# A change to a kernel

A Trainium2 kernel in Tile. Each change is traced through the code before it is run; then its result is given, and at the end why.

## The inputs

From the reference program:

~~~python
kernel_name = 'mk_decoder_postln_d1_seqx_r2_0d2d95'
~~~

The reference program's inputs, by name, type and shape:

~~~text
x: float32 [8, 512, 512]
ctx_1024: float32 [8, 512, 512]
mask_BxS2_bf1: bool [8, 512]
L0_attn_ln_w: float32 [512]
L0_attn_ln_b: float32 [512]
L0_attn_in_proj_w: float32 [512, 2048]
L0_attn_conv_w: float32 [1024, 4]
L0_attn_conv_b: float32 [1024]
L0_attn_x_proj_w: float32 [1024, 64]
L0_attn_dt_proj_w: float32 [32, 1024]
L0_attn_dt_proj_b: float32 [1024]
L0_attn_A_log: float32 [1024, 16]
L0_attn_D_param: float32 [1024]
L0_attn_out_proj_w: float32 [1024, 512]
L0_attn_res_scale: float32 [1]
L0_xattn_Wq: float32 [512, 512]
L0_xattn_bq: float32 [512]
L0_xattn_Wk: float32 [512, 512]
L0_xattn_bk: float32 [512]
L0_xattn_Wv: float32 [512, 512]
L0_xattn_bv: float32 [512]
L0_xattn_Wo: float32 [512, 512]
L0_xattn_bo: float32 [512]
L0_ffn_wg: float32 [32, 512]
L0_ffn_w1: float32 [32, 512, 512]
L0_ffn_w2: float32 [32, 512, 512]
L0_ffn_w3: float32 [32, 512, 512]
L0_ffn_sw1: float32 [512, 512]
L0_ffn_sw2: float32 [512, 512]
L0_ffn_sw3: float32 [512, 512]
~~~

## The kernel

This version passes the check below. Parts that the changes do not touch are left out, as marked.

~~~python
from contextlib import ExitStack
import concourse.bass as bass
import concourse.tile as tile
from concourse import mybir
from concourse.masks import make_identity
F32 = mybir.dt.float32
I32 = mybir.dt.int32
U8 = mybir.dt.uint8
AF = mybir.ActivationFunctionType
ALU = mybir.AluOpType
AX = mybir.AxisListType
PSUM = bass.MemoryType.PSUM
DRAM = bass.MemoryType.DRAM
P = 128
B, S, D = 8, 512, 512
DC = D // P
EPS = 1e-5
LN_EXP = "natural_log_exp_and_others"
DI = 1024
NST = 16
RANK = 32
CC = DI // P
T = 256
NT_ = T // P
NG = 4
HP = P // 2
NPB = 3
NH = 16
HD = 32
SC = S // P
E = 32
K = 4
G = 8
EG = E // G
LG = 4
N = B * S
CAP = int(1.25 * N * K / E)
SLOTS = E * CAP
CJ = CAP // P
HALF = CAP // 2
ROW = D + E + 1
def rsqrt(nc, pool, var, n, name):
    v = pool.tile([P, n], F32, tag=f"{name}v")
    nc.vector.tensor_scalar(v, var, EPS, None, ALU.add)
    r = pool.tile([P, n], F32, tag=f"{name}r")
    nc.scalar.activation(r, v, AF.Ln)
    nc.scalar.activation(r, r, AF.Exp, scale=-0.5)
    m = pool.tile([P, n], F32, tag=f"{name}m")
# ... lines 49 to 51 left out
    o = pool.tile([P, n], F32, tag=f"{name}o")
    nc.vector.tensor_tensor(o, r, m, ALU.mult)
    return o
def layernorm(nc, pool, tiles, outs, name):
    n = len(tiles)
    mv = pool.tile([P, n, 2], F32, tag=f"{name}mv")
    for j, t in enumerate(tiles):
        st = pool.tile([P, 6], F32, tag=f"{name}st")
        nc.vector.bn_stats(st, t)
        nc.vector.bn_aggr(mv[:, j, :], st)
    r = rsqrt(nc, pool, mv[:, :, 1], n, name)
    less = pool.tile([P, n], F32, tag=f"{name}less")
    nc.vector.scalar_tensor_tensor(less, mv[:, :, 0], -1.0, r, ALU.mult, ALU.mult)
    for j, (t, o) in enumerate(zip(tiles, outs)):
        nc.scalar.activation(o, t, AF.Identity, bias=less[:, j : j + 1], scale=r[:, j : j + 1])
def layers(ctx, tc, a, x1d, filld, based, xbuf):
    nc = tc.nc
    cp = ctx.enter_context(tc.tile_pool(name="l_const", bufs=1))
    sm = ctx.enter_context(tc.tile_pool(name="l_small", bufs=2))
    gm = ctx.enter_context(tc.tile_pool(name="l_gate", bufs=1))
    p1 = ctx.enter_context(tc.tile_pool(name="l_p1", bufs=1))
    p2 = ctx.enter_context(tc.tile_pool(name="l_p2", bufs=2))
    p3 = ctx.enter_context(tc.tile_pool(name="l_p3", bufs=2))
    bcp = ctx.enter_context(tc.tile_pool(name="l_bc", bufs=4))
    dp = ctx.enter_context(tc.tile_pool(name="l_dram", bufs=2, space=DRAM))
    psm = ctx.enter_context(tc.tile_pool(name="l_psm", bufs=2, space=PSUM))
    psy = ctx.enter_context(tc.tile_pool(name="l_psy", bufs=1, space=PSUM))
    pss = ctx.enter_context(tc.tile_pool(name="l_pss", bufs=2, space=PSUM))
    pso = ctx.enter_context(tc.tile_pool(name="l_pso", bufs=1, space=PSUM))
    ident = cp.tile([P, P], F32, name="l_ident")
    make_identity(nc, ident)
    twice = cp.tile([P, HP], F32, name="l_twice")
    nc.vector.tensor_tensor(twice, ident[:, 0:HP], ident[:, HP:P], ALU.add)
    def const(name, shape, src):
        t = cp.tile(shape, F32, name=f"l_{name}")
        nc.sync.dma_start(t, src)
        return t
    def rows(w):
        return w.rearrange("(c p) f -> p c f", p=P)
    lnw = const("lnw", [P, DC], a["ln_w"])
    lnb = const("lnb", [P, DC], a["ln_b"])
    cw = const("cw", [P, CC, 4], rows(a["conv_w"]))
# ... lines 94 to 97 left out
    dpar = const("dpar", [P, CC], a["D_param"])
    rs = const("rs", [P, 1], a["res_scale"].partition_broadcast(P))
    aneg = cp.tile([P, CC, 2, NST // NG, NG // 2], F32, name="l_aneg")
# ... lines 101 to 110 left out
    conv_tail = cp.tile([P, CC, 3], F32, name="l_conv_tail")
    state = cp.tile([P, CC, NST // NG, NG], F32, name="l_state")
    nothing = cp.tile([P, NG, 1], F32, name="l_nothing")
    nc.gpsimd.memset(nothing, 0.0)
    das = [cp.tile([P, NG, T + 1], F32, name=f"l_da{i}") for i in range(2)]
# ... lines 116 to 121 left out
    bo = const("bo", [P, D], a["bo"].partition_broadcast(P))
    wg = const("wg", [P, DC, E], rows(a["wg"]))
    ones = cp.tile([P, P], F32, name="l_ones")
    nc.gpsimd.memset(ones, 1.0)
    before = cp.tile([P, P], F32, name="l_before")
# ... lines 127 to 129 left out
    lower = cp.tile([P, G, G], F32, name="l_lower")
# ... lines 131 to 139 left out
    early = cp.tile([P, SC, E], F32, name="l_early")
# ... lines 141 to 143 left out
    first = cp.tile([P, SC, E], F32, name="l_first")
    nc.gpsimd.iota(
        first, pattern=[[0, SC], [CAP, E]], base=-SLOTS, channel_multiplier=0, allow_small_or_imprecise_dtypes=True
    )
    taken = cp.tile([P, SC + 1, E], F32, name="l_taken")
    nc.gpsimd.memset(taken, 0.0)
    qas, kas = [], []
    for i in range(NPB):
        qas.append(cp.tile([P, S], F32, name=f"l_qa{i}"))
        kas.append(cp.tile([P, S], F32, name=f"l_ka{i}"))
# ... lines 154 to 156 left out
    va = cp.tile([P, SC, NH // 2, 3 * HD], F32, name="l_va")
    nc.gpsimd.memset(va[:, :, :, HD : 2 * HD], 1.0)
    mu8 = p3.tile([P, D], F32, tag="row", name="mu8").bitcast(U8)[0:B, 0:S]
    nc.sync.dma_start(mu8, a["mask"])
    fl = p3.tile([P, D], F32, tag="row", name="fl")
    nc.vector.tensor_copy(fl[0:B, :], mu8)
    nc.vector.tensor_scalar(fl[0:B, :], fl[0:B, :], -1.0, 1e8, ALU.add, ALU.mult)
    nc.sync.dma_start(filld, fl[0:B, :])
    def big(tag, name):
        return p1.tile([P, SC * (ROW if tag == "s1" else D)], F32, tag=tag, name=name)
    def quad(tag, name):
        return big(tag, name)[:, 0 : DC * S].rearrange("p (c t) -> p c t", c=DC)
    zero = big("s3", "zero")[:, 0:ROW]
    nc.gpsimd.memset(zero, 0.0)
    nc.gpsimd.iota(zero.bitcast(I32)[:, D + E :], pattern=[[0, 1]], base=N, channel_multiplier=1)
    nc.sync.dma_start(based[N : N + P, :], zero[:, 0:D])
    def clear(e):
        nc.sync.dma_start(
            xbuf[e * CAP : (e + 1) * CAP, :].rearrange("(j p) d -> p j d", p=P),
            zero.unsqueeze(1).to_broadcast([P, CJ, ROW]),
        )
    def pieces():
        w_in, w_out = rows(a["in_proj_w"]), rows(a["out_proj_w"])
        xs = [w_in[:, :, 2 * q * P : 2 * (q + 1) * P] for q in range(CC // 2)]
        zs = [w_in[:, :, DI + 2 * q * P : DI + 2 * (q + 1) * P] for q in range(CC // 2)]
        outs = [w_out[:, 2 * q : 2 * q + 2, :] for q in range(CC // 2)]
        n = B * (S // T)
        order = list(xs)
        for i in range(n):
            order += (outs if i else []) + zs + (xs if i + 1 < n else [])
        order += outs
        got = None
        for src in order + [None]:
            nxt = None
            if src is not None:
                nxt = p2.tile([P, 4 * 2 * P], F32, tag="wm", name="wm").rearrange(
                    "p (c f) -> p c f", c=src.shape[1]
                )
                nc.sync.dma_start(nxt, src)
            if got is not None:
                yield got
            got = nxt
    piece = pieces()
    def load_x(b, t, f):
        f["xt"] = xt = p1.tile([P, NT_, D], F32, tag="xt", name="xt")
        nc.sync.dma_start(xt, a["x"][b, t * T : (t + 1) * T, :].rearrange("(j p) d -> p j d", p=P))
    def norm_x(f):
        xt = f["xt"]
        xs = [xt[:, j, :] for j in range(NT_)]
        layernorm(nc, sm, xs, xs, "ln1")
    def flip_x(q, f):
        if q == 0:
            f["xnT"], f["xs"] = p1.tile([P, DC, T], F32, tag="xnT", name="xnT"), {}
        xn, xnT = f["xt"], f["xnT"]
        ps = psm.tile([P, 2, T], F32, tag="mm", name="ps_t")
        for i in range(2):
            dc = 2 * q + i
            for j in range(NT_):
                nc.tensor.transpose(ps[:, i, j * P : (j + 1) * P], xn[:, j, dc * P : (dc + 1) * P], ident)
        def scaled():
            for i in range(2):
                dc = 2 * q + i
                nc.scalar.activation(
                    xnT[:, dc, :], ps[:, i, :], AF.Identity, bias=lnb[:, dc : dc + 1], scale=lnw[:, dc : dc + 1]
                )
        return scaled
    def project(f, name):
        w = next(piece)
        ps = psm.tile([P, 2, T], F32, tag="mm", name=name)
        for i in range(2):
            for dc in range(DC):
                nc.tensor.matmul(
                    ps[:, i, :],
                    w[:, dc, i * P : (i + 1) * P],
                    f["xnT"][:, dc, :],
                    start=(dc == 0),
                    stop=(dc == DC - 1),
                )
        return ps
    def convolve(t, q, f):
        c0 = 2 * q
        ps = project(f, "ps_x")
        def first_tap():
            xp = p1.tile([P, 2, T + 3], F32, tag="xp", name="xp")
            if t == 0:
                nc.gpsimd.memset(xp[:, :, 0:3], 0.0)
            else:
                nc.gpsimd.tensor_copy(xp[:, :, 0:3], conv_tail[:, c0 : c0 + 2, :])
            nc.scalar.copy(xp[:, :, 3:], ps)
            if t < S // T - 1:
                nc.gpsimd.tensor_copy(conv_tail[:, c0 : c0 + 2, :], xp[:, :, T : T + 3])
            f["xs"][q] = xs = p2.tile([P, 2, T], F32, tag="xs", name="xs", bufs=6)
            for i in range(2):
                c = c0 + i
                nc.scalar.activation(
                    xs[:, i, :], xp[:, i, 0:T], AF.Identity, bias=cb[:, c : c + 1], scale=cw[:, c, 0:1]
                )
            def other_taps():
                for i in range(2):
                    acc = xs[:, i, :]
                    for k in range(1, 4):
                        nc.vector.scalar_tensor_tensor(
                            acc, xp[:, i, k : k + T], cw[:, c0 + i, k : k + 1], acc, ALU.mult, ALU.add
                        )
            return other_taps
        return first_tap
    def gate_x(q, f):
        if q == 0:
            f["zs"] = p1.tile([P, CC, T], F32, tag="zs", name="zs")
        ps = project(f, "ps_z")
        return lambda: nc.scalar.copy(f["zs"][:, 2 * q : 2 * q + 2, :], ps) and None
    def silu(*tiles):
        for v in tiles:
            tc.keep_in_program_order(nc.scalar.activation(v, v, AF.Silu))
        tc.keep_in_program_order(nc.scalar.preload_act_table_set(LN_EXP))
    def x_proj(f):
        psd = psm.tile([P, 2, T], F32, tag="mm", name="ps_d")
        for c in range(CC):
            nc.tensor.matmul(
                psd[0:64, 0, :], w_x[:, c, :], f["xs"][c // 2][:, c % 2, :], start=(c == 0), stop=(c == CC - 1)
            )
        def spill():
            f["xd"] = xd = p1.tile([64, T], F32, tag="xd", name="xd")
            nc.scalar.copy(xd, psd[0:64, 0, :])
            f["scr"] = scr = dp.tile([2 * NST, T], F32, tag="scr", name="scr")
            nc.sync.dma_start(scr, xd[RANK : RANK + 2 * NST, :])
        return spill
    def bcast(f, g):
        got = []
        for r0 in (g * NG, NST + g * NG):
            t = bcp.tile([P, NG // 2, T], F32, tag="bc", name="bc")
            for r in range(2):
                n0 = r0 + r * NG // 2
                nc.sync.dma_start(
                    t[r * HP : (r + 1) * HP], f["scr"][n0 : n0 + NG // 2, :].partition_broadcast(HP)
                )
            got.append(t.unsqueeze(1).to_broadcast([P, 2, NG // 2, T]))
        return got
    def prepare(q, f):
        ps = psm.tile([P, 2, T], F32, tag="mm", name="ps_dt")
        for i in range(2):
            c = 2 * q + i
            nc.tensor.matmul(
                ps[:, i, :], w_dt[:, c * P : (c + 1) * P], f["xd"][0:RANK, :], start=True, stop=True
            )
        def exponentials():
            u = p1.tile([P, 2, T], F32, tag="u", name="u")
            dt = p1.tile([P, 2, T], F32, tag="dt", name="dt")
            for i in range(2):
                c = 2 * q + i
                nc.scalar.activation(u[:, i, :], ps[:, i, :], AF.Abs, bias=b_dt[:, c : c + 1])
                nc.scalar.activation(dt[:, i, :], ps[:, i, :], AF.Relu, bias=b_dt[:, c : c + 1])
            nc.scalar.activation(u, u, AF.Exp, scale=-1.0)
            l = p1.tile([P, 2, T], F32, tag="l", name="l")
            nc.scalar.activation(l, u, AF.Ln, bias=1.0)
            w = dtx = p1.tile([P, 2, T], F32, tag="dtx", name="dtx")
            nc.scalar.activation(w, u, AF.Identity, bias=1.0)
            def both():
                nc.vector.scalar_tensor_tensor(w, w, -1.0, u, ALU.add, ALU.subtract)
                nc.vector.tensor_tensor(l, l, w, ALU.subtract)
                nc.vector.tensor_tensor(dt, dt, l, ALU.add)
                nc.vector.tensor_tensor(dtx, dt, f["xs"][q], ALU.mult)
                for i in range(2):
                    c = 2 * q + i
                    nc.scalar.activation(
                        f["xs"][q][:, i, :], f["xs"][q][:, i, :], AF.Identity, scale=dpar[:, c : c + 1]
                    )
                f["ready", q] = []
                for src in (dt, dtx):
                    to = p2.tile([P, 2, 2, T], F32, tag=f"both{len(f['ready', q])}", name="both")
                    for r in range(2):
                        for j in range(2):
                            nc.sync.dma_start(to[r * HP : (r + 1) * HP, :, j, :], src[j * HP : (j + 1) * HP])
                    f["ready", q].append(to)
            return both
        return exponentials
    def decays(c, g, dt, da):
        for n in range(NG):
            j, m = n // 2, n % 2
            nc.scalar.activation(da[:, n, 1:], dt[:, c % 2, j, :], AF.Exp, scale=aneg[:, c, j, g, m : m + 1])
    def carry(t, c, g):
        last = state[:, c, g].unsqueeze(2)
        h = p3.tile([P, NG, T + 1], F32, tag="h", name="h", bufs=4)
        nc.scalar.copy(h[:, :, 0:1], last if t else nothing)
        return h
    def scan(t, c, g, dtx, bc, da, h):
        steps = h.rearrange("p (j m) t -> p j m t", j=2)[:, :, :, 1:]
        nc.vector.tensor_tensor(
            steps, dtx[:, c % 2].unsqueeze(2).to_broadcast([P, 2, NG // 2, T]), bc[0], ALU.mult
        )
        flat = h.rearrange("p n t -> p (n t)")
        nc.vector.tensor_tensor_scan(flat, da.rearrange("p n t -> p (n t)"), flat, 0.0, ALU.mult, ALU.add)
        if t < S // T - 1:
            nc.vector.tensor_copy(state[:, c, g].unsqueeze(2), h[:, :, T : T + 1])
    def collect(c, g, h, bc, py, f):
        if g == 0:
            for j in range(2):
                nc.tensor.matmul(
                    py[j * HP : (j + 1) * HP, c % 2, :],
                    ident[:, j * HP : (j + 1) * HP],
                    f["xs"][c // 2][:, c % 2, :],
                    start=(c % 2 == 0),
                    stop=False,
                )
        steps = h.rearrange("p (j m) t -> p j m t", j=2)[:, :, :, 1:]
        nc.vector.tensor_tensor(steps, steps, bc[1], ALU.mult)
        for m in range(NG // 2):
            for j in range(2):
                s = (g, m, c % 2)
                nc.tensor.matmul(
                    py[j * HP : (j + 1) * HP, c % 2, :],
                    twice,
                    h[:, j * 2 + m, 1:],
# ... lines 370 to 372 left out
    def gated(q, f, py):
        f["xs"].pop(q)
        pair = f["zs"][:, 2 * q : 2 * q + 2, :]
        nc.vector.tensor_tensor(pair, pair, py, ALU.mult)
    def twice_x(b, t, f):
        f["o"] = o = p1.tile([P, NT_, D], F32, tag="xt", name="o")
        nc.sync.dma_start(o, a["x"][b, t * T : (t + 1) * T, :].rearrange("(j p) d -> p j d", p=P))
        nc.scalar.mul(o, o, 2.0)
    def back(half, b, t, f):
        if half == 0:
            f["po"] = [psm.tile([P, D], F32, tag="mm", name="po") for j in range(NT_)]
        yg, o, pos = f["zs"], f["o"], f["po"]
        for q in range(half * CC // 4, (half + 1) * CC // 4):
            w = next(piece)
            for j in range(NT_):
                for i in range(2):
                    c = 2 * q + i
                    nc.tensor.matmul(
                        pos[j], yg[:, c, j * P : (j + 1) * P], w[:, i, :], start=(c == 0), stop=(c == CC - 1)
                    )
        if half == 0:
            return
        def norm():
            outs = [o[:, j, :] for j in range(NT_)]
            for j in range(NT_):
                nc.vector.scalar_tensor_tensor(outs[j], pos[j], rs, outs[j], ALU.mult, ALU.add)
            layernorm(nc, sm, outs, outs, "ln2")
            r0 = b * S + t * T
            nc.sync.dma_start(x1d[r0 : r0 + T, :].rearrange("(j p) d -> p j d", p=P), o)
        return norm
    loaded = {}
    def load(name):
        loaded[name] = w = p2.tile([P, DC, D], F32, tag="wa", name="wa")
        nc.sync.dma_start(w, rows(a[name]))
    def new(shape, name):
        return gm.tile([P, SC, *shape], F32, tag=name, name=name)
    def wide(t, shape):
        return t.to_broadcast([P, SC, *shape])
    def pick(b, x2t, x2T, st):
        pl = psm.tile([P, SC, E], F32, tag="mm", name="ps_l")
        for j in range(SC):
            for dc in range(DC):
                nc.tensor.matmul(
                    pl[:, j, :], x2T[:, dc, j * P : (j + 1) * P], wg[:, dc, :], start=(dc == 0), stop=(dc == DC - 1)
                )
        return lambda: choose(b, x2t, pl, st)
    def choose(b, x2t, pl, st):
        m1 = new([1], "g_m1")
        nc.vector.tensor_reduce(m1, pl, AX.X, ALU.max)
        sc = new([E], "g_sc")
        nc.vector.tensor_tensor(sc, pl, wide(m1, [E]), ALU.subtract)
        nc.scalar.activation(sc, sc, AF.Exp)
        nc.vector.tensor_reduce(m1, sc, AX.X, ALU.add)
        nc.vector.reciprocal(m1, m1)
        nc.vector.tensor_tensor(sc, sc, wide(m1, [E]), ALU.mult)
        gs = new([G], "g_gs")
        nc.vector.tensor_reduce(gs.unsqueeze(3), sc.rearrange("p j (g e) -> p j g e", g=G), AX.X, ALU.max)
        rank = new([G], "g_rank")
        square = [P, SC, G, G]
        other = gs.unsqueeze(2).to_broadcast(square)
        own = gs.unsqueeze(3).to_broadcast(square)
        eq = gm.tile(square, F32, tag="g_eq", name="g_eq")
        nc.vector.tensor_tensor(eq, other, own, ALU.is_equal)
        nc.vector.tensor_tensor(eq, eq, lower.unsqueeze(1).to_broadcast(square), ALU.mult)
        gt = gm.tile(square, F32, tag="g_gt", name="g_gt")
        nc.vector.tensor_tensor(gt, other, own, ALU.is_gt)
        nc.vector.tensor_tensor(gt, gt, eq, ALU.add)
        nc.vector.tensor_reduce(rank.unsqueeze(3), gt, AX.X, ALU.add)
        nc.vector.tensor_scalar(rank, rank, float(LG), None, ALU.is_lt)
        kept = rank.unsqueeze(3).to_broadcast([P, SC, G, EG])
        work = new([E], "g_work")
        w4 = work.rearrange("p j (g e) -> p j g e", g=G)
        nc.vector.tensor_tensor(w4, sc.rearrange("p j (g e) -> p j g e", g=G), kept, ALU.mult)
        nc.vector.tensor_scalar(rank, rank, -1.0, None, ALU.add)
        nc.vector.tensor_tensor(w4, w4, kept, ALU.add)
        picked = []
        w = new([K], "g_w")
        for k in range(K):
            nc.vector.tensor_reduce(w[:, :, k : k + 1], work, AX.X, ALU.max)
            oh = gm.tile([P, SC, E], F32, tag=f"g_oh{k}", name="g_oh")
            nc.vector.tensor_tensor(
                oh, work, wide(w[:, :, k : k + 1], [E]), ALU.is_equal
            )
            nc.vector.tensor_tensor(oh, oh, early, ALU.mult)
            m2 = new([1], "g_m2")
            nc.vector.tensor_reduce(m2, oh, AX.X, ALU.max)
# ... lines 459 to 476 left out
    def place(picked, any_, st):
        flat = any_.rearrange("p j e -> p (j e)")
        pbn = psm.tile([P, 2, SC * E], F32, tag="mm", name="ps_b")
        pb, pn = pbn[:, 0, :], pbn[:, 1, :]
        nc.tensor.matmul(pb, before, flat, start=True, stop=True)
        nc.tensor.matmul(pn, ones, flat, start=True, stop=True)
        return lambda: locate(picked, pb, pn, st)
    def locate(picked, pb, pn, st):
        for j in range(SC):
            nc.vector.tensor_tensor(taken[:, j + 1, :], taken[:, j, :], pn[:, j * E : (j + 1) * E], ALU.add)
        pos = new([E], "g_sc")
# ... lines 488 to 499 left out
        st["dest"] = dest = gm.tile([P, SC, K], I32, tag="g_dest", name="dest")
        nc.vector.tensor_scalar(dest, ds_, float(SLOTS), None, ALU.add)
    def send(j, st):
        for k in range(K):
            put = nc.gpsimd.indirect_dma_start(
                out=xbuf,
                out_offset=bass.IndirectOffsetOnAxis(ap=st["dest"][:, j, k : k + 1], axis=0),
                in_=st["x2t"][:, j, :],
                in_offset=None,
                bounds_check=SLOTS - 1,
                oob_is_err=False,
            )
            tc.declare_no_dep(put.ins, group="slots", reason="other slots")
            tc.add_to_no_dep_group("slots", put.ins)
    def units(b):
        st = {}
        todo = []
        def unit(weight):
            return lambda fn: todo.append((weight, fn, False))
        @unit(0)
        def _():
            load("Wv")
            st["cT"] = cT = quad("s2", "cT")
            nc.sync.dma_start(cT, rows(a["ctx"][b]))
            st["mk"] = mk = p1.tile([P, S], U8, tag="mk", name="mk")
            nc.sync.dma_start(mk, a["mask"][b : b + 1, :].to_broadcast([P, S]))
            st["x1T"] = quad("s1", "x1T")
        def fetch(j):
            st["xr", j] = xr = p2.tile([P, D], F32, tag="xr", name="xr")
            nc.sync.dma_start(xr, x1d[b * S + j * P : b * S + (j + 1) * P, :])
        def flip(j):
            xr = st.pop(("xr", j))
            if j + 1 < SC:
                fetch(j + 1)
            ps = psm.tile([P, DC, P], F32, tag="mm", name="ps_tr")
            for dc in range(DC):
                nc.tensor.transpose(ps[:, dc, :], xr[:, dc * P : (dc + 1) * P], ident)
            return lambda: nc.scalar.copy(st["x1T"][:, :, j * P : (j + 1) * P], ps) and None
        def dense(lhs, rhs):
            ps = psm.tile([P, S], F32, tag="mm", name="ps_p")
            for dc in range(DC):
                nc.tensor.matmul(ps, lhs(dc), rhs(dc), start=(dc == 0), stop=(dc == DC - 1))
            return ps
        def values(pc):
            if pc == 0:
                load("Wk")
            w, cT = loaded["Wv"], st["cT"]
            ps = dense(lambda dc: cT[:, dc, pc * P : (pc + 1) * P], lambda dc: w[:, dc, :])
            return lambda: nc.scalar.copy(
                va[:, pc].rearrange("p i (j d) -> p i j d", d=HD)[:, :, 0:3:2, :],
                ps.rearrange("p (i j d) -> p i j d", j=2, d=HD),
            ) and None
        def keys(oc):
            if oc == 0:
                load("Wq")
                st["kT"] = quad("s4", "kT")
            w, cT = loaded["Wk"], st["cT"]
            ps = dense(lambda dc: w[:, dc, oc * P : (oc + 1) * P], lambda dc: cT[:, dc, :])
            return lambda: nc.vector.scalar_tensor_tensor(
                st["kT"][:, oc, :], ps, bk[:, oc : oc + 1], st["mk"], ALU.add, ALU.mult
            ) and None
        def queries(oc):
            if oc == 0:
                load("Wo")
                st["qT"] = quad("s3", "qT")
            w, x1T = loaded["Wq"], st["x1T"]
            ps = dense(lambda dc: w[:, dc, oc * P : (oc + 1) * P], lambda dc: x1T[:, dc, :])
            return lambda: nc.scalar.activation(
                st["qT"][:, oc, :], ps, AF.Identity, bias=bq[:, oc : oc + 1], scale=HD**-0.5
            ) and None
        def spread(i):
            n = (b * NH // 2 + i) % NPB
            st[i] = qa, ka = qas[n], kas[n]
            for j in range(2):
                r0, r1 = (i % 2) * 2 * HD + j * HD, j * 2 * HD
                nc.sync.dma_start(qa[r1 : r1 + HD, :], st["qT"][r0 : r0 + HD, i // 2, :])
                nc.sync.dma_start(ka[r1 : r1 + HD, :], st["kT"][r0 : r0 + HD, i // 2, :])
                nc.sync.dma_start(ka[r1 + HD : r1 + HD + 1, :], filld[b : b + 1, :])
        def maximum(i, lt):
            qa, ka = st[i]
            if lt == 0:
                st["mx", i] = p2.tile([P, SC, 2], F32, tag="mx", name="mx")
            ps = pss.tile([P, 2, S], F32, tag="sc", name="ps_s")
            for j in range(2):
                r = slice(j * 2 * HD, j * 2 * HD + HD + 1)
                nc.tensor.matmul(ps[:, j, :], qa[r, lt * P : (lt + 1) * P], ka[r, :], start=True, stop=True)
            mx = st["mx", i]
            return lambda: nc.vector.tensor_reduce(mx[:, lt, :].unsqueeze(2), ps, AX.X, ALU.max) and None
        def negate(i):
            mx = st.pop(("mx", i))
            pm = psm.tile([P, S], F32, tag="mm", name="ps_m")
            for lt in range(SC):
                nc.tensor.transpose(pm[0:2, lt * P : (lt + 1) * P], mx[:, lt, :], ident)
            def put():
                nm = p3.tile([P, D], F32, tag="row", name="nm")
                nc.scalar.mul(nm[0:2, :], pm[0:2, :], -1.0)
                for j in range(2):
                    r0 = j * 2 * HD + HD + 1
                    nc.sync.dma_start(st[i][0][r0 : r0 + 1, :], nm[j : j + 1, :])
            return put
        def weigh(i, kc):
            qa, ka = st[i]
            ps = pss.tile([P, 2, S], F32, tag="sc", name="ps_t")
            for j in range(2):
                r = slice(j * 2 * HD, j * 2 * HD + HD + 2)
                nc.tensor.matmul(ps[:, j, :], ka[r, kc * P : (kc + 1) * P], qa[r, :], start=True, stop=True)
            def exponentials():
                st["eT", i, kc] = eT = p2.tile([P, 2, S], F32, tag="eT", name="eT")
                nc.scalar.activation(eT, ps, AF.Exp)
            return exponentials
        def gather(i, kc):
            if kc == 0:
                st["po"] = pso.tile([P, S], F32, tag="po", name="po")
# ... lines 613 to 625 left out
            def split():
                raw = p3.tile([P, D], F32, tag="row", name="raw")
                nc.scalar.copy(raw, po)
                if i % 2 == 0:
                    st["total"] = p1.tile([P, S], F32, tag="total", name="total")
                attT, total, oc = st["attT"], st["total"], i // 2
                for j in range(2):
                    r0, r1 = (0, HD) if j == 0 else (3 * HD, 2 * HD)
                    to = slice((i % 2) * 2 * HD + j * HD, (i % 2) * 2 * HD + (j + 1) * HD)
                    nc.sync.dma_start(attT[to, oc, :], raw[r0 : r0 + HD, :])
                    nc.sync.dma_start(total[to, :], raw[r1 : r1 + HD, :])
            return split
        def divide(oc):
            attT, total = st["attT"], st["total"]
            r = p3.tile([P, D], F32, tag="row", name="r")
            nc.scalar.activation(r, total, AF.Ln)
            nc.scalar.activation(r, r, AF.Exp, scale=-1.0)
            nc.vector.tensor_tensor(total, total, r, ALU.mult)
            nc.vector.scalar_tensor_tensor(total, total, -2.0, r, ALU.add, ALU.mult)
            nc.vector.scalar_tensor_tensor(
                attT[:, oc, :], attT[:, oc, :], -1.0, total, ALU.mult, ALU.mult
            )
        def output(lt):
            if lt == 0:
                st["x2t"] = big("s1", "x2t").rearrange("p (j r) -> p j r", j=SC)
                st["x2"] = [st["x2t"][:, j, 0:D] for j in range(SC)]
            xr = st.pop(("xr", lt))
            if lt + 1 < SC:
                fetch(lt + 1)
            w, attT = loaded["Wo"], st["attT"]
            pp = dense(lambda dc: attT[:, dc, lt * P : (lt + 1) * P], lambda dc: w[:, dc, :])
            def add_up():
                nc.vector.tensor_tensor(xr, pp, xr, ALU.add)
                nc.vector.tensor_tensor(st["x2"][lt], xr, bo, ALU.add)
                if lt == SC - 1:
                    layernorm(nc, sm, st["x2"], st["x2"], "ln3")
            return add_up
        def flip2(j):
            if j == 0:
                load("sw3")
                st["x2T"] = quad("s4", "x2T")
            ps = psm.tile([P, DC, P], F32, tag="mm", name="ps_tr")
            for dc in range(DC):
                nc.tensor.transpose(ps[:, dc, :], st["x2"][j][:, dc * P : (dc + 1) * P], ident)
            return lambda: nc.scalar.copy(st["x2T"][:, :, j * P : (j + 1) * P], ps) and None
        def hidden(name, ic):
            x2T = st["x2T"]
            if name == "sw1" and ic == 0:
                st["hT"] = quad("s3", "hT")
            if name == "sw3" and ic == 0:
                load("sw2")
            w, hT = loaded[name], st["hT"]
            ps = dense(lambda dc: w[:, dc, ic * P : (ic + 1) * P], lambda dc: x2T[:, dc, :])
            def use():
                if name == "sw3":
                    nc.vector.tensor_tensor(hT[:, ic, :], hT[:, ic, :], ps, ALU.mult)
                    return
                nc.scalar.copy(hT[:, ic, :], ps)
                if ic == DC - 1:
                    silu(hT)
            return use
        def shared(j):
            w, hT = loaded["sw2"], st["hT"]
            pz = dense(lambda dc: hT[:, dc, j * P : (j + 1) * P], lambda dc: w[:, dc, :])
            def out():
                z = p3.tile([P, D], F32, tag="row", name="z")
                nc.vector.tensor_tensor(z, pz, st["x2"][j], ALU.add)
                r0 = b * S + j * P
                nc.sync.dma_start(based[r0 : r0 + P, :], z)
            return out
        def add(weight, fn, *args, dry=False):
            todo.append((weight, lambda: fn(*args), dry))
        for j in range(SC):
            add(3.4, values, j)
        for j in range(DC):
            add(3.4, keys, j)
            if j == 2:
                add(0, fetch, 0)
        for j in range(SC):
            add(0.5, flip, j)
        for j in range(DC):
            add(3.4, queries, j, dry=(j == 0))
        add(0, spread, 0)
        add(0, spread, 1)
        pairs, ahead = NH // 2, SC + 2
        late = []
        def max_at(m):
            if late:
                add(0.4, negate, late.pop())
            if m < pairs * SC:
                add(0.9, maximum, m // SC, m % SC)
                if m % SC == SC - 1:
                    late.append(m // SC)
        for m in range(ahead):
            max_at(m)
        add(0, load, "sw1")
        for n in range(pairs * SC + 4):
            i, k = n // SC, n % SC
            if k == 0 and i + 2 < pairs:
                add(0, spread, i + 2)
            max_at(n + ahead)
            if i < pairs:
                add(0.9, weigh, i, k)
            if 0 < n <= pairs * SC:
                add(0.9, gather, (n - 1) // SC, (n - 1) % SC)
            if n > 3 and (n - 3) % (2 * SC) == 0:
                add(0, divide, (n - 3) // (2 * SC) - 1, dry=(n > pairs * SC))
        add(0, fetch, 0)
        for lt in range(SC):
            add(3.4, output, lt)
        for j in range(SC):
            add(0.5, flip2, j, dry=(j == 0))
        for ic in range(DC):
            add(3.4, hidden, "sw1", ic, dry=(ic == 0))
            if ic == 0:
                add(1.5, lambda: pick(b, st["x2t"], st["x2T"], st))
        for ic in range(DC):
            add(3.4, hidden, "sw3", ic)
            if ic == (2 if b == B - 1 else 3):
                add(0.5, lambda: place(*st["picked"], st))
        sends = [(0, send, j, st) for j in range(SC)]
        if b == B - 1:
            for part in sends:
                add(*part)
        for j in range(SC):
            add(3.4, shared, j, dry=(j == 0))
            if b < B - 1:
                add(*sends[j])
        return todo
    load("Wo")
    rep = p3.tile([P, D], F32, tag="row", name="rep")
    psb = psm.tile([P, D], F32, tag="mm", name="ps_bo")
    for dc in range(DC):
# ... lines 759 to 761 left out
        )
    nc.vector.tensor_tensor(bo, bo, psb, ALU.add)
    chunks = [(b, t) for b in range(B) for t in range(S // T)]
    steps = [(q, g, i) for q in range(CC // 2) for g in range(NST // NG) for i in range(2)]
    left = []
    def settle():
        got = [part() for part in left]
        left[:] = [x for x in got if x]
    def dry():
        while left:
            settle()
    def do(fn, *args, first=False):
        if first:
            dry()
        rest = fn(*args)
        settle()
        if rest:
            left.append(rest)
    def work(k):
        front = 6.9 if k in (1, 2) else 3.4 if 3 <= k < 7 or k in (12, 15, 18, 21, 24) else 1.0 if k in (11, 26) else 0.0
        return 1.2 + front
    f = {}
    load_x(0, 0, f)
    norm_x(f)
    for q in range(DC // 2):
        do(flip_x, q, f)
    for q in range(CC // 2):
        do(convolve, 0, q, f, first=(q == 0))
    dry()
    silu(*f["xs"].values())
    do(x_proj, f)
    dry()
    do(prepare, 0, f)
    dry()
    bc, n = bcast(f, 0), 0
    decays(0, 0, f["ready", 0][0], das[0])
    old, side = None, []
    for i, (b, t) in enumerate(chunks):
        nf = {}
        after = chunks[i + 1] if i + 1 < len(chunks) else None
        if t == 0 and b:
            side, spent = units(b - 1), 0.0
            own = [work(k) for k in range(len(steps))] * 2
            whole = sum(own) + sum(x[0] for x in side)
        py = None
        for k, (q, g, ci) in enumerate(steps):
            if ci == 0:
                if (q, g) != (CC // 2 - 1, NST // NG - 1):
                    bcn = bcast(f, (g + 1) % (NST // NG))
                else:
                    bcn = bcast(nf, 0) if after else None
            h = carry(t, 2 * q + ci, g)
            if k + 1 < len(steps) or after:
                nq, ng, ni = steps[(k + 1) % len(steps)]
                decays(2 * nq + ni, ng, (f if k + 1 < len(steps) else nf)["ready", nq][0], das[(n + 1) % 2])
            scan(t, 2 * q + ci, g, f["ready", q][1], bc, das[n % 2], h)
            n += 1
            if k % 8 == 0:
                if k:
                    gated(q - 1, f, py)
                elif old:
                    gated(CC // 2 - 1, old[2], old[3])
                py = psy.tile([P, 2, T], F32, tag="py", name="py")
            if k == 0 and old:
                twice_x(*old[:3])
            if k in (1, 2) and old:
                do(back, k - 1, *old[:3], first=True)
            if 3 <= k < 7:
                do(gate_x, k - 3, f, first=(k == 3))
            if k == 7:
                dry()
                silu(f["zs"])
            if k % 8 == 3:
                if q + 1 < CC // 2:
                    do(prepare, q + 1, f)
                elif after:
                    do(prepare, 0, nf)
            if after:
                if k == 5:
                    load_x(*after, nf)
                if k == 9:
                    norm_x(nf)
                if k == 11:
                    for j in range(DC // 2):
                        do(flip_x, j, nf)
                if k in (12, 15, 18, 21):
                    do(convolve, after[1], (k - 12) // 3, nf, first=(k == 12))
                if k == 23:
                    dry()
                    silu(*nf["xs"].values())
                if k == 24:
                    do(x_proj, nf)
            if side and (k >= 3 or t and k == 0):
                at = t * len(steps) + k + 1
                while side and spent + sum(own[:at]) <= whole * at / len(own):
                    w, fn, alone = side.pop(0)
                    spent += w
                    do(fn, first=alone)
            settle()
            collect(2 * q + ci, g, h, bc, py, f)
            if ci == 1:
                bc = bcn
            if i < 2 and k % 2:
                clear(i * E // 2 + k // 2)
        while t and side:
            _, fn, alone = side.pop(0)
            do(fn, first=alone)
        old = (b, t, f, py)
        f = nf
    gated(CC // 2 - 1, old[2], old[3])
    twice_x(*old[:3])
    for j in range(2):
        do(back, j, *old[:3], first=True)
    dry()
    for _, fn, alone in units(B - 1):
        do(fn, first=alone)
    dry()
def experts(ctx, tc, a, xbuf, based):
    nc = tc.nc
    cp = ctx.enter_context(tc.tile_pool(name="e_const", bufs=1))
    wp = ctx.enter_context(tc.tile_pool(name="e_w", bufs=2))
    p2 = ctx.enter_context(tc.tile_pool(name="e_p2", bufs=2))
    psh = ctx.enter_context(tc.tile_pool(name="e_psh", bufs=4, space=PSUM))
    pst = ctx.enter_context(tc.tile_pool(name="e_pst", bufs=2, space=PSUM))
    pso = ctx.enter_context(tc.tile_pool(name="e_pso", bufs=2, space=PSUM))
    ident = cp.tile([P, P], F32, name="e_ident")
    make_identity(nc, ident)
    def load(e):
        got = []
        xe = p2.tile([P, CJ, ROW], F32, tag="xe", name="xe")
        nc.sync.dma_start(xe, xbuf[e * CAP : (e + 1) * CAP, :].rearrange("(j p) d -> p j d", p=P))
        got.append(xe)
        for n in ("w1", "w3", "w2"):
            w = wp.tile([P, DC, D], F32, tag=n, name=n)
            nc.sync.dma_start(w, a[n][e].rearrange("(c p) f -> p c f", p=P))
            got.append(w)
        return got
    nxt = load(0)
    for e in range(E):
        xe, w1, w3, w2 = nxt
        nxt = load(e + 1) if e + 1 < E else None
        xT = p2.tile([P, DC, CAP], F32, tag="xT", name="xT")
        for j in range(CJ):
            ps = pst.tile([P, D], F32, tag="tr", name="ps_t")
# ... lines 906 to 908 left out
        hT = p2.tile([P, DC, CAP], F32, tag="hT", name="hT")
        for ic in range(DC):
            for hf in range(2):
                cols = slice(hf * HALF, (hf + 1) * HALF)
                p_1 = psh.tile([P, HALF], F32, tag="h", name="ps_h1")
# ... lines 914 to 917 left out
                p_3 = psh.tile([P, HALF], F32, tag="h", name="ps_h3")
# ... lines 919 to 924 left out
        for j in range(CJ):
            po = pso.tile([P, D], F32, tag="po", name="po")
# ... lines 927 to 930 left out
            y = p2.tile([P, D], F32, tag="y", name="y", bufs=2 * CJ)
# ... lines 932 to 940 left out
def finish(ctx, tc, based, out):
    nc = tc.nc
    sm = ctx.enter_context(tc.tile_pool(name="c_small", bufs=4))
    pp = ctx.enter_context(tc.tile_pool(name="c_p", bufs=4))
    tc.keep_in_program_order(nc.scalar.preload_act_table_set(LN_EXP))
    for i in range(B):
        rows = slice(i * S, (i + 1) * S)
        acc = pp.tile([P, SC, D], F32, tag="acc", name="acc")
        nc.sync.dma_start(acc, based[rows, :].rearrange("(j p) d -> p j d", p=P))
        o = pp.tile([P, SC, D], F32, tag="o", name="o")
        layernorm(nc, sm, [acc[:, j, :] for j in range(SC)], [o[:, j, :] for j in range(SC)], "ln4")
        nc.scalar.dma_start(out[rows, :].rearrange("(j p) d -> p j d", p=P), o)
def program(tc, a, out):
    nc = tc.nc
    with tc.tile_pool(name="dram", bufs=1, space=DRAM) as dram:
        x1d = dram.tile([N, D], F32, name="x1d")
        filld = dram.tile([B, S], F32, name="filld")
        based = dram.tile([N + P, D], F32, name="based")
        xbuf = dram.tile([SLOTS, ROW], F32, name="xbuf")
# ... lines 960 to 966 left out
def kernel(**inputs):
# ... lines 968 to 971 left out
    def cols(v):
        return v.reshape(-1, P).T
# ... lines 974 to 981 left out
    for name, v in inputs.items():
# ... lines 983 to 985 left out
        args[short] = nc.dram_tensor(f"in_{short}", v.shape, mybir.dt.from_np(v.dtype), kind="ExternalInput").ap()
    out = nc.dram_tensor("out", (N, D), F32, kind="ExternalOutput").ap()
# ... lines 988 to 992 left out
~~~

## The check

Each version is built for the chip and then run in the instruction-level simulator with its race detector on. The run must end, and the outputs must be finite and agree with the reference within bounds. A version can fail by a data race, a semaphore race, a deadlock, NaN or inf, wrong values, a read of memory that it has not written, or a refusal by the build. The simulator fills memory that was never written with NaN and refuses most reads of bytes that still belong to an earlier tile. Tile gives a tile its slot at its first write; tiles of one tag take their slots in the order in which the code first writes them, while other ready work may be reordered; a deadlock over slots is found when the kernel is built.

## Change 1, to the kernel above

~~~diff
--- before.py
+++ after.py
@@ -175,6 +175,11 @@
             xbuf[e * CAP : (e + 1) * CAP, :].rearrange("(j p) d -> p j d", p=P),
             zero.unsqueeze(1).to_broadcast([P, CJ, ROW]),
         )
+    def add_to(out, in_):
+        nc.gpsimd.dma_start(out=out, in_=in_, accum_op=ALU.add)
+    def one_more(out, in_, then):
+        add_to(out, in_)
+        return then
     def pieces():
         w_in, w_out = rows(a["in_proj_w"]), rows(a["out_proj_w"])
         xs = [w_in[:, :, 2 * q * P : 2 * (q + 1) * P] for q in range(CC // 2)]
@@ -238,27 +243,24 @@
         ps = project(f, "ps_x")
         def first_tap():
             xp = p1.tile([P, 2, T + 3], F32, tag="xp", name="xp")
-            if t == 0:
-                nc.gpsimd.memset(xp[:, :, 0:3], 0.0)
-            else:
-                nc.gpsimd.tensor_copy(xp[:, :, 0:3], conv_tail[:, c0 : c0 + 2, :])
+            nc.scalar.copy(xp[:, :, 0:3], conv_tail[:, c0 : c0 + 2, :] if t else nothing[:, 0:2, :].to_broadcast([P, 2, 3]))
             nc.scalar.copy(xp[:, :, 3:], ps)
             if t < S // T - 1:
-                nc.gpsimd.tensor_copy(conv_tail[:, c0 : c0 + 2, :], xp[:, :, T : T + 3])
+                nc.scalar.copy(conv_tail[:, c0 : c0 + 2, :], xp[:, :, T : T + 3])
             f["xs"][q] = xs = p2.tile([P, 2, T], F32, tag="xs", name="xs", bufs=6)
             for i in range(2):
                 c = c0 + i
                 nc.scalar.activation(
                     xs[:, i, :], xp[:, i, 0:T], AF.Identity, bias=cb[:, c : c + 1], scale=cw[:, c, 0:1]
                 )
-            def other_taps():
-                for i in range(2):
-                    acc = xs[:, i, :]
-                    for k in range(1, 4):
-                        nc.vector.scalar_tensor_tensor(
-                            acc, xp[:, i, k : k + T], cw[:, c0 + i, k : k + 1], acc, ALU.mult, ALU.add
-                        )
-            return other_taps
+            return lambda: tap(1, xp, xs)
+        def tap(k, xp, xs):
+            more = p2.tile([P, 2, T], F32, tag="tap", name="tap")
+            for i in range(2):
+                nc.scalar.mul(more[:, i, :], xp[:, i, k : k + T], cw[:, c0 + i, k : k + 1])
+            add_to(xs, more)
+            if k < 3:
+                return lambda: tap(k + 1, xp, xs)
         return first_tap
     def gate_x(q, f):
         if q == 0:
@@ -307,28 +309,27 @@
                 nc.scalar.activation(u[:, i, :], ps[:, i, :], AF.Abs, bias=b_dt[:, c : c + 1])
                 nc.scalar.activation(dt[:, i, :], ps[:, i, :], AF.Relu, bias=b_dt[:, c : c + 1])
             nc.scalar.activation(u, u, AF.Exp, scale=-1.0)
-            l = p1.tile([P, 2, T], F32, tag="l", name="l")
+            l = p2.tile([P, 2, T], F32, tag="tap", name="l")
             nc.scalar.activation(l, u, AF.Ln, bias=1.0)
-            w = dtx = p1.tile([P, 2, T], F32, tag="dtx", name="dtx")
+            w = p1.tile([P, 2, T], F32, tag="w", name="w")
             nc.scalar.activation(w, u, AF.Identity, bias=1.0)
-            def both():
-                nc.vector.scalar_tensor_tensor(w, w, -1.0, u, ALU.add, ALU.subtract)
-                nc.vector.tensor_tensor(l, l, w, ALU.subtract)
-                nc.vector.tensor_tensor(dt, dt, l, ALU.add)
-                nc.vector.tensor_tensor(dtx, dt, f["xs"][q], ALU.mult)
-                for i in range(2):
-                    c = 2 * q + i
-                    nc.scalar.activation(
-                        f["xs"][q][:, i, :], f["xs"][q][:, i, :], AF.Identity, scale=dpar[:, c : c + 1]
-                    )
-                f["ready", q] = []
-                for src in (dt, dtx):
-                    to = p2.tile([P, 2, 2, T], F32, tag=f"both{len(f['ready', q])}", name="both")
-                    for r in range(2):
-                        for j in range(2):
-                            nc.sync.dma_start(to[r * HP : (r + 1) * HP, :, j, :], src[j * HP : (j + 1) * HP])
-                    f["ready", q].append(to)
-            return both
+            nc.scalar.activation(w, w, AF.Identity, scale=-1.0, bias=1.0)
+            add_to(w, u)
+            return lambda: one_more(w, l, lambda: one_more(w, dt, lambda: both(w, u)))
+        def both(dt, dtx):
+            nc.vector.tensor_tensor(dtx, dt, f["xs"][q], ALU.mult)
+            for i in range(2):
+                c = 2 * q + i
+                nc.scalar.activation(
+                    f["xs"][q][:, i, :], f["xs"][q][:, i, :], AF.Identity, scale=dpar[:, c : c + 1]
+                )
+            f["ready", q] = []
+            for src in (dt, dtx):
+                to = p2.tile([P, 2, 2, T], F32, tag=f"both{len(f['ready', q])}", name="both")
+                for r in range(2):
+                    for j in range(2):
+                        nc.sync.dma_start(to[r * HP : (r + 1) * HP, :, j, :], src[j * HP : (j + 1) * HP])
+                f["ready", q].append(to)
         return exponentials
     def decays(c, g, dt, da):
         for n in range(NG):
@@ -374,12 +375,9 @@
         f["xs"].pop(q)
         pair = f["zs"][:, 2 * q : 2 * q + 2, :]
         nc.vector.tensor_tensor(pair, pair, py, ALU.mult)
-    def twice_x(b, t, f):
-        f["o"] = o = p1.tile([P, NT_, D], F32, tag="xt", name="o")
-        nc.sync.dma_start(o, a["x"][b, t * T : (t + 1) * T, :].rearrange("(j p) d -> p j d", p=P))
-        nc.scalar.mul(o, o, 2.0)
     def back(half, b, t, f):
         if half == 0:
+            f["o"] = p1.tile([P, NT_, D], F32, tag="xt", name="o")
             f["po"] = [psm.tile([P, D], F32, tag="mm", name="po") for j in range(NT_)]
         yg, o, pos = f["zs"], f["o"], f["po"]
         for q in range(half * CC // 4, (half + 1) * CC // 4):
@@ -392,14 +390,18 @@
                     )
         if half == 0:
             return
+        x = a["x"][b, t * T : (t + 1) * T, :].rearrange("(j p) d -> p j d", p=P)
+        def scaled():
+            for j in range(NT_):
+                nc.scalar.mul(o[:, j, :], pos[j], rs)
+            add_to(o, x)
+            return lambda: one_more(o, x, norm)
         def norm():
             outs = [o[:, j, :] for j in range(NT_)]
-            for j in range(NT_):
-                nc.vector.scalar_tensor_tensor(outs[j], pos[j], rs, outs[j], ALU.mult, ALU.add)
             layernorm(nc, sm, outs, outs, "ln2")
             r0 = b * S + t * T
             nc.sync.dma_start(x1d[r0 : r0 + T, :].rearrange("(j p) d -> p j d", p=P), o)
-        return norm
+        return scaled
     loaded = {}
     def load(name):
         loaded[name] = w = p2.tile([P, DC, D], F32, tag="wa", name="wa")
@@ -431,10 +433,10 @@
         square = [P, SC, G, G]
         other = gs.unsqueeze(2).to_broadcast(square)
         own = gs.unsqueeze(3).to_broadcast(square)
-        eq = gm.tile(square, F32, tag="g_eq", name="g_eq")
+        both = p3.tile([P, D], F32, tag="row", name="g_eq").rearrange("p (n j g h) -> p n j g h", n=2, j=SC, g=G)
+        eq, gt = both[:, 0], both[:, 1]
         nc.vector.tensor_tensor(eq, other, own, ALU.is_equal)
         nc.vector.tensor_tensor(eq, eq, lower.unsqueeze(1).to_broadcast(square), ALU.mult)
-        gt = gm.tile(square, F32, tag="g_gt", name="g_gt")
         nc.vector.tensor_tensor(gt, other, own, ALU.is_gt)
         nc.vector.tensor_tensor(gt, gt, eq, ALU.add)
         nc.vector.tensor_reduce(rank.unsqueeze(3), gt, AX.X, ALU.add)
@@ -524,9 +526,11 @@
             st["mk"] = mk = p1.tile([P, S], U8, tag="mk", name="mk")
             nc.sync.dma_start(mk, a["mask"][b : b + 1, :].to_broadcast([P, S]))
             st["x1T"] = quad("s1", "x1T")
-        def fetch(j):
+        def fetch(j, more=None):
             st["xr", j] = xr = p2.tile([P, D], F32, tag="xr", name="xr")
             nc.sync.dma_start(xr, x1d[b * S + j * P : b * S + (j + 1) * P, :])
+            if more is not None:
+                add_to(xr, more)
         def flip(j):
             xr = st.pop(("xr", j))
             if j + 1 < SC:
@@ -651,12 +655,11 @@
                 st["x2"] = [st["x2t"][:, j, 0:D] for j in range(SC)]
             xr = st.pop(("xr", lt))
             if lt + 1 < SC:
-                fetch(lt + 1)
+                fetch(lt + 1, bo)
             w, attT = loaded["Wo"], st["attT"]
             pp = dense(lambda dc: attT[:, dc, lt * P : (lt + 1) * P], lambda dc: w[:, dc, :])
             def add_up():
-                nc.vector.tensor_tensor(xr, pp, xr, ALU.add)
-                nc.vector.tensor_tensor(st["x2"][lt], xr, bo, ALU.add)
+                nc.vector.tensor_tensor(st["x2"][lt], pp, xr, ALU.add)
                 if lt == SC - 1:
                     layernorm(nc, sm, st["x2"], st["x2"], "ln3")
             return add_up
@@ -711,7 +714,7 @@
         late = []
         def max_at(m):
             if late:
-                add(0.4, negate, late.pop())
+                add(0.4, negate, late.pop(), dry=True)
             if m < pairs * SC:
                 add(0.9, maximum, m // SC, m % SC)
                 if m % SC == SC - 1:
@@ -730,7 +733,7 @@
                 add(0.9, gather, (n - 1) // SC, (n - 1) % SC)
             if n > 3 and (n - 3) % (2 * SC) == 0:
                 add(0, divide, (n - 3) // (2 * SC) - 1, dry=(n > pairs * SC))
-        add(0, fetch, 0)
+        add(0, fetch, 0, bo)
         for lt in range(SC):
             add(3.4, output, lt)
         for j in range(SC):
@@ -778,7 +781,7 @@
         if rest:
             left.append(rest)
     def work(k):
-        front = 6.9 if k in (1, 2) else 3.4 if 3 <= k < 7 or k in (12, 15, 18, 21, 24) else 1.0 if k in (11, 26) else 0.0
+        front = 6.9 if k in (1, 2) else 3.4 if 3 <= k < 7 or k in (10, 13, 16, 19, 24) else 1.0 if k % 8 in (1, 3) else 0.0
         return 1.2 + front
     f = {}
     load_x(0, 0, f)
@@ -786,7 +789,7 @@
     for q in range(DC // 2):
         do(flip_x, q, f)
     for q in range(CC // 2):
-        do(convolve, 0, q, f, first=(q == 0))
+        do(convolve, 0, q, f, first=True)
     dry()
     silu(*f["xs"].values())
     do(x_proj, f)
@@ -822,8 +825,6 @@
                 elif old:
                     gated(CC // 2 - 1, old[2], old[3])
                 py = psy.tile([P, 2, T], F32, tag="py", name="py")
-            if k == 0 and old:
-                twice_x(*old[:3])
             if k in (1, 2) and old:
                 do(back, k - 1, *old[:3], first=True)
             if 3 <= k < 7:
@@ -839,13 +840,13 @@
             if after:
                 if k == 5:
                     load_x(*after, nf)
+                if k == 7:
+                    norm_x(nf)
                 if k == 9:
-                    norm_x(nf)
-                if k == 11:
                     for j in range(DC // 2):
                         do(flip_x, j, nf)
-                if k in (12, 15, 18, 21):
-                    do(convolve, after[1], (k - 12) // 3, nf, first=(k == 12))
+                if k in (10, 13, 16, 19):
+                    do(convolve, after[1], (k - 10) // 3, nf, first=(k == 10))
                 if k == 23:
                     dry()
                     silu(*nf["xs"].values())
@@ -869,7 +870,6 @@
         old = (b, t, f, py)
         f = nf
     gated(CC // 2 - 1, old[2], old[3])
-    twice_x(*old[:3])
     for j in range(2):
         do(back, j, *old[:3], first=True)
     dry()
~~~

### Trace

1. The hunks, in order.
- `add_to`, `one_more`: GpSimd accumulating DMA.
- `convolve`: halo copies move to ScalarE; taps become `more` (p2, tag "tap", 2 slots) plus `add_to(xs, more)`, one tap per `settle`.
- `prepare`: `l` moves to "tap"; tag "dtx" becomes "w"; sums become three `add_to`; `u` is reused as `dtx`.
- `twice_x` removed; `back` allocates `o` (tag "xt"), `scaled` writes it, x is added twice by DMA.
- `choose`: `eq`, `gt` share one p3 "row" tile.
- `fetch`, `output`: `bo` added by DMA into `xr`.
- `negate` gets `dry=True`.
- `work` weights; prologue `convolve` always dry; `norm_x` at k=7, `flip_x` at 9, `convolve` at 10, 13, 16, 19.

2. Legality. The Trainium skill, "DMA: Bandwidth & Descriptors", states that accumulation during DMA is GpSimd-issued only, that DMA cannot reach PSUM, and that an accumulate must wait for other accesses of the same bytes. All `add_to` operands are fp32 SBUF tiles or DRAM `x`, issued by `nc.gpsimd`. Each destination is a pool tile without `declare_no_dep`, so Tile orders its writes. `nc.scalar.mul(o[:, j, :], pos[j], rs)` reads PSUM on ScalarE with a [P,1] scale, which that engine permits. `nothing[:, 0:2, :]` is [P,2,1], memset at the start, broadcast to [P,2,3].

3. Arithmetic of `prepare`. Old: dt + l − ((w−1) − u). New: w = 1+u, then 1−w, plus u, plus l, plus dt: the same sum. `both(w, u)` writes `u = w * xs` after the last reader of `u`; the copies go out as (w, u) = (dt, dtx). `back`: rs·pos + x + x equals the old 2x + rs·pos. `output`: pp + (x1 + bo), and all four fetches feeding `output` carry `bo`, while those feeding `flip` carry none. `both` in `choose`: 2·4·8·8 = 512 = D, halves disjoint.

4. Space. "tap" adds 2 × 2048 bytes; "l" frees 2048; "dtx" to "w" is even; `g_eq`, `g_gt` free 2 × 1024. Net zero.

5. Is `f["ready", q]` traced in time? The chain is now exponentials, one_more, one_more, both: four settles. `prepare` at k%8==3 settles once at the end of each of k=3, 4, 5, 6, so `both` is traced by k=6; `decays` for the next pair is traced at k=7. For `nf`, k=27 gives k=30, and `decays(…nf["ready", 0]…)` comes at k=31. The prologue uses `dry()`.

6. Are the taps traced before `both` or `silu` use `xs`? `convolve` at k: `first_tap` at end of k, tap 1, 2, 3 by end of k+3 at the latest. At k=19 this ends by k=22, and k=23 runs `dry()` before `silu`. Tag "xp" has one slot: the old tap 3 is settled at the latest inside the next `do(convolve)` at k+3, before its own `first_tap` is queued. The old `xp` has all its readers traced before the new one is written.

7. Tag "tap" with two slots, chunk 0 (no side work, slowest settles). k=10: `first_tap`. k=11: `do(prepare)` settles tap 1; end of k=11 settles tap 2, then exponentials writes `l`. End of k=12: tap 3, then `one_more(w, l)`. Write order: more1, more2, l, more3. `l` needs more1 freed, more3 needs more2 freed; both are freed by DMAs already traced. At k=19 `prepare` precedes `convolve`: `do(convolve)` settles tap 3 of the earlier pair, then `l`; end of k=19 traces `one_more(w, l)`, then `first_tap`. At most one `l` and one `more` are open together, which two slots hold.

8. Tag "xt", one slot. `o` is first written by `scaled`, queued at k=2 and settled at end of k=2. `gate_x` at k=3 has `first=True`, so `dry()` traces the second add, `norm` and the store to `x1d`. `load_x` at k=5 follows. The earlier `xt` is freed by `flip_x` at k=9 of the previous chunk. `pos` slots of "mm" are freed by `scaled`, traced before `ps_z`. Side units that read `x1d` of batch b−1 start at k≥3, after that dry. In the tail, `dry()` follows `back`.

9. Tag "xs", six slots. At k=8, 16, 24 `gated` pops pairs 0, 1, 2 of the current chunk. New tiles at k=10, 13, 16, 19. At k=10: 3+1; k=13: 3+2 = 5; k=16: 2+3 = 5; k=19: 2+4 = 6. The sixth fits. The k=16 tile is the seventh allocation counted from current pair 0, with pairs 0 and 1 fully read by k=15. At k=19 live tiles are current 2, 3 and new 0 to 3. The next new tile comes at k=10 of the next chunk, with new 1 to 3 live. No seventh is needed.

10. Tag "xnT", one slot: `gate_x` of `f` reads it at k=3 to 6; `flip_x(nf)` writes at k=9. `scaled` for j=0 settles in the second `do`, j=1 at end of k=9, and `first=(k == 10)` dries anyway. The piece order per chunk stays outs (k=1, 2), zs (3 to 6), xs (10 to 19), matching `order`.

11. `conv_tail`: written at t=0 by ScalarE after `xp[:, :, 3:]`, read at t=1 for the same c0. Same engine, ordered by Tile's tile dependencies.

12. Tag "mm", two slots. Each `do` allocates one tile and then settles the earlier continuation, so every tile's reader is traced within the next settle. k=11: `ps_dt` follows `ps_x` of k=10, already read. k=19: `ps_dt`, `ps_x`, then side units; the second `do` settles exponentials before a third tile is written. `negate` reads `mx`, whose last reduce is now always traced by the added dry.

13. Tag "row" (p3, two slots). The new tile in `choose` lives from `eq` to the `rank` reduce, all VectorE, inside one continuation. Other users near it (`z` in `shared`) come later and are freed by their own DMAs. The rest of `choose` is left out and may or may not use these names.

14. GpSimd queue neighbours. `add_to` shares the queue with `send`, the indirect scatters into `xbuf`. Can a scatter block an add that it depends on? Scatters wait on `dest`, `x2t` and the `clear` DMAs, all traced earlier; `clear` finishes in chunk 1, and the first sends come in chunk 3. Apart from the slot of `xr`, taken next, an add behind a scatter waits only on earlier-traced work. `fetch(lt+1, bo)` is traced before `add_up(lt-1)`? `output(lt)` fetches `xr(lt+1)` while `xr(lt-1)` awaits `add_up(lt-1)`, traced in the following settle, with two slots. The fetch on the sync queue, and now the add on GpSimd, wait for that slot; `add_up(lt-1)` needs `pp(lt-1)`, the add on `xr(lt-1)` and, for lt-1 = 0, the "s1" slot of `x1T`, whose readers are traced earlier; all of these are earlier, so no cycle forms.

15. Side scheduling: `work` alters only weights; leftover units drain in `while t and side`.

16. Weighing. No step found a certain fault: sums match, space is even, slot counts reach but do not exceed their limits. The riskiest new access is the pair of accumulating DMAs into `o` and the three into `w`, which need ordering by Tile; `norm` and `both` are traced after them through `one_more`, and `first=(k == 3)` closes the "xt" handover. Residual risks are a slot deadlock from the tight "xs" and "tap" counts and a build refusal of the accumulating DMA or the broadcast ScalarE copy. The forecast is a pass.

Verdict before the run: it passes the check (chance of passing: 66 in 100).

### Result

The version passed the check. It also gave the right result on a Trainium2 chip.

## Why change 1 passed

A near version deadlocked:

~~~text
DeadlockException: Deadlock detected!
Tile xp_300 (needed by I-301, InstTensorCopy from kernel.py::246) is waiting for a slot of tag 'xp' (without tag= or offset=, a tile's tag is its name) of pool 'l_p1' (bufs=1); all of that tag's slots are held by xp_278.
Tile h_545 (needed by I-546, InstTensorCopy from kernel.py::341) is waiting for a slot of tag 'h' (without tag= or offset=, a tile's tag is its name) of pool 'l_p3' (bufs=4); all of that tag's slots are held by h_441, h_458, h_481, h_495.
Tile ps_x_309 (needed by I-310, InstMatmult from kernel.py::233) is waiting for a slot of tag 'mm' of pool 'l_psm' (bufs=2); all of that tag's slots are held by ps_x_269, ps_x_287.
[cut]
~~~

From that version to this one:

~~~diff
--- before.py
+++ after.py
@@ -434,7 +434,6 @@
         other = gs.unsqueeze(2).to_broadcast(square)
         own = gs.unsqueeze(3).to_broadcast(square)
-        eq, gt = p3.tile([P, D], F32, tag="row", name="g_eq").rearrange(
-            "p (n j g h) -> n p j g h", n=2, j=SC, g=G
-        )
+        both = p3.tile([P, D], F32, tag="row", name="g_eq").rearrange("p (n j g h) -> p n j g h", n=2, j=SC, g=G)
+        eq, gt = both[:, 0], both[:, 1]
         nc.vector.tensor_tensor(eq, other, own, ALU.is_equal)
         nc.vector.tensor_tensor(eq, eq, lower.unsqueeze(1).to_broadcast(square), ALU.mult)
@@ -716,5 +715,5 @@
         def max_at(m):
             if late:
-                add(0.4, negate, late.pop())
+                add(0.4, negate, late.pop(), dry=True)
             if m < pairs * SC:
                 add(0.9, maximum, m // SC, m % SC)
@@ -791,5 +790,5 @@
         do(flip_x, q, f)
     for q in range(CC // 2):
-        do(convolve, 0, q, f, first=(q == 0))
+        do(convolve, 0, q, f, first=True)
     dry()
     silu(*f["xs"].values())
~~~

The weakest place is tag "xp" (pool `l_p1`, one slot) in the prologue. The change spreads the taps over settles: `first_tap` writes `xp`, and `tap` 1, 2 and 3 read it one settle each. `settle` runs every queued part once, oldest first. In the near version, `do(convolve, 0, q, f, first=(q == 0))` dried only at q=0. The settle of q=1 traced `first_tap` of pair 0. The settle of q=2 traced tap 1 of pair 0, then `first_tap` of pair 1, which writes a new `xp` while taps 2 and 3 on the old one come later in the code. The message fits: xp_300 waits for the slot held by xp_278; the `h` and `ps_x` waits likely follow from it. The printed part does not name the rest of the cycle, but the code closes it through tag "tap". The settle of q=3 traces tap 1 of pair 1 before tap 3 of pair 0, and tiles of one tag are first written in code order. The last reader of the old `xp` therefore waits behind a `more` that needs the new `xp`. The build found it, so no program reached a chip.

`first=True` calls `dry()` before each `convolve`, so all three taps are traced before the next `xp` is written. In the kernel before the change, `first=(q == 0)` was safe because `other_taps` read all taps in one settle, ahead of the next `first_tap`. The safe condition is that every reader of a one-slot tile is traced before the next tile of that tag is first written. A reader traced later deadlocks when it has to wait for work that needs the new tile, as tap 3 did. A version differing only in that line: not run.

The trace in hindsight. The forecast was right. Step 6 applied the deciding rule, but only to the main loop; the prologue's `first=True` was listed in step 1 and never tested, and step 16 ranked other risks above it. Step 7 is false in "`do(convolve)` settles tap 3 of the earlier pair, then `l`": at k=19 `do(prepare)` settles tap 3 and `do(convolve)` settles only the part that writes `l`; the write order it gives still holds. Step 12 is false in "Each `do` allocates one tile" and in placing every reader within the next settle: `back` at k=1 takes both "mm" slots for `po`, and `scaled` reads them only at the end of k=2; no other "mm" tile is written in between. Step 13 rested on left-out lines of `choose`. The result settles the "xs" and "tap" slot doubts and the build doubts on accumulating DMA and the broadcast copy.

To carry over. When a change splits the readers of a one-slot tile over several deferred continuations, replay `settle` at every call site, the prologue included, and check that the last reader is traced before the next tile of that tag is first written.
